# A change to a kernel

A Trainium2 kernel in raw Bass. Each change is traced through the code before it is run; then its result is given, and at the end why.

## The inputs

From the reference program:

~~~python
kernel_name = 'mk_conv_seq_d2_conv_nchw96_r4_8a7427'
~~~

The reference program's inputs, by name, type and shape:

~~~text
x: float32 [32, 24, 56, 56]
L0_conv_conv_w: float32 [24, 1, 7, 7]
L0_conv_conv_b: float32 [24]
L0_conv_ln_g: float32 [24]
L0_conv_ln_b: float32 [24]
L0_conv_w1: float32 [24, 96]
L0_conv_b1: float32 [96]
L0_conv_w2: float32 [96, 24]
L0_conv_b2: float32 [24]
L0_conv_layer_scale: float32 [24, 1, 1]
L1_conv_fc1_w: float32 [24, 24]
L1_conv_fc1_b: float32 [24]
L1_conv_fc1_s: float32 [24]
L1_conv_fc1_t: float32 [24]
L1_conv_ew: float32 [48, 48]
L1_conv_eb: float32 [48]
L1_conv_es: float32 [48]
L1_conv_et: float32 [48]
L1_conv_fc2_w: float32 [24, 48]
L1_conv_fc2_b: float32 [24]
L1_conv_fc2_s: float32 [24]
L1_conv_fc2_t: float32 [24]
~~~

## The kernel

This version passes the check below.

~~~python
import concourse.bass as bass
import concourse.mybir as mybir
from contextlib import ExitStack
B, C, HW = 32, 24, 56
F = 4 * C
O = 2 * C
KS = 7
PAD = KS // 2
WS = 8
NN = WS * WS
NB = 8
IMG = HW * HW
CHAN = C * IMG
G = 4
Q = B // (2 * G)
SR = WS
L = SR * HW
NS = HW // SR
NI = Q * NS
NSTEP = 2 * NI
WX = HW // WS
NBLK = 4
LB = L // NBLK
NU = NI * WX
GR = 64 + O
W2 = HW // 2
NSH = (KS + 1) // 2
NCB = 4
ICH = B // 2
KC = 64 + HW
ZL = 2 * HW - 1
NEG = -16384.0
NY = 3
AHEAD = 4
NX = 3
COLS = {}
_at = 0
for _name, _n in (("center", 128), ("mean4", G), ("norm4", G), ("ident", 128), ("negi", NN), ("row_j", 1),
                  ("keep", 1), ("one", 1), ("side", 2),
                  ("w1", F), ("w2", 32), ("ls_row", 32), ("ln_g", 1), ("ln_b", 1), ("b1", 1), ("b2", 1), ("ls", 1),
                  ("conv_b", C),
                  ("fc1", 128), ("s1", 1), ("b1f", 1), ("t1", 1),
                  ("edge_p", G * O), ("edge_a", O), ("edge_b", O), ("edge_t", O), ("es_row", O),
                  ("fc2", 64), ("s2_row", 64), ("s2", 1), ("b2f", 1), ("t2", 1)):
    COLS[_name] = (_at, _n)
    _at += _n
NCOL = _at
def build(nc, x, zfilt, params, out):
    F32, BF, U16 = mybir.dt.float32, mybir.dt.bfloat16, mybir.dt.uint16
    ALU, ACT = mybir.AluOpType, mybir.ActivationFunctionType
    ctx = ExitStack()
    with ctx:
        def sb(name, shape, dt=F32):
            return ctx.enter_context(nc.sbuf_tensor(name, shape, dt))
        def sem(name):
            return ctx.enter_context(nc.semaphore(name))
        def at_least(eng, s, count):
            if isinstance(count, int) and count <= 0:
                return
            eng.wait_ge(s, count)
        conv_d = nc.dram_tensor("conv_d", (C, 2, HW, B, W2), F32, kind="Internal").ap()
        x1_d = nc.dram_tensor("x1_d", (NI, G, 2 * C, L), F32, kind="Internal").ap()
        idx_d = nc.dram_tensor("idx_d", (2 * WX, 2, NN, 2, 2 * NB), U16, kind="Internal").ap()
        par = sb("par", [128, NCOL])
        def P(name):
            a, n = COLS[name]
            return par[:, a:a + n]
        toep = [sb(f"toep{i}", [KC, NSH, KC]) for i in range(NCB)]
        xrows = sb("xrows", [128, NCB, B, HW + 2 * PAD])
        xrow = [xrows[:, i, :, :] for i in range(NCB)]
        flat = xrows[:, :, :, :].rearrange("p n b w -> p (n b w)")
        NBUF = 4
        NH = 4
        ht = sb("ht", [128, NBUF, L])
        xt = sb("xt", [128, NBUF, L])
        x1o = sb("x1o", [128, NBUF, L])
        sq = sb("sq", [128, L])
        hcs = sb("hcs", [128, NBUF, L])
        ve = sb("ve", [LB, NBLK * G])
        rs = sb("rs", [LB, NBLK * G])
        rse = sb("rse", [LB, 2, NBLK, G, 32])
        cvo = [t[0:KC, 2 * i:2 * i + 2, :].rearrange("p a l -> p (a l)") for t in (x1o, hcs) for i in range(2)]
        hn = sb("hn", [128, 2, L])
        gl = flat[0:F, 0:2 * G * L].rearrange("p (k g l) -> p k g l", k=2, g=G)
        hr = flat[:, 2 * G * L:(2 * G + 2 * NH) * L].rearrange("p (a l) -> p a l", l=L)
        w1g = sb("w1g", [128, F])
        w2s = sb("w2s", [F, 32])
        b1s = sb("b1s", [F, 1])
        b2s = sb("b2s", [128, 1])
        mhalf = sb("mhalf", [128, WX * G])
        c1 = sb("c1", [128, 1])
        wp = sb("wp", [128, G, O])
        wq = sb("wq", [128, O])
        ws = sb("ws", [128, O])
        f2 = sb("f2", [128, 2, 64])
        c2 = sb("c2", [128, 1])
        identb = sb("identb", [128, 128], BF)
        nidentb = sb("nidentb", [128, 128], BF)
        negb = sb("negb", [128, G, NN], BF)
        x1t = ht[:, :, :].rearrange("p (b u) l -> p b u l", b=2)
        x1r = xt[:, :, :].rearrange("p (b u) l -> p b u l", b=2)
        outs = x1o[:, :, :].rearrange("p (b u) l -> p b u l", b=2)
        yb = sb("yb", [128, NY, WX, 2, NN])
        xc = sb("xc", [128, WX, 2, NN])
        xa = sb("xa", [128, 2, WX, 2, 2, NN])
        rnt = sb("rnt", [128, WX, 2, NN])
        xs = sb("xs", [128, 2, WX, 2, NN])
        sq2 = sb("sq2", [128, 2 * L])
        nv = sb("nv", [128, WX * G])
        hsq = sb("hsq", [128, WX * G])
        rn = sb("rn", [128, WX * G])
        rne = sb("rne", [128, WX, G, 32])
        t8 = sb("t8", [128, 2, G, NB])
        idx = sb("idx", [128, NX, G, NB], U16)
        idxb = sb("idxb", [128, NX, NN, G, NB], U16)
        onehot = sb("onehot", [128, 2, NN, G, NB], BF)
        pb = sb("pb", [128, 3, 3, G, O], BF)
        pf = sb("pf", [128, 2, G * O])
        rest = sb("rest", [128, G * O])
        gel = sb("gel", [GR, 2, G, NN, NB])
        top = sb("top", [GR, 2, G, NN])
        og = sb("og", [GR, 2, G, WX, NN])
        bank = ctx.enter_context(nc.psum_tensor("bank", [128, 8, 512], F32))
        par_in, zeroed, mhalf_set = sem("par_in"), sem("zeroed"), sem("mhalf_set")
        ready, lnb_dot, edge_set = sem("ready"), sem("lnb_dot"), sem("edge_set")
        conv_in = [sem(f"conv_in{i}") for i in range(NCB)]
        conv_dup, conv_zeroed, toep_zeroed = sem("conv_dup"), sem("conv_zeroed"), sem("toep_zeroed")
        conv_mm = sem("conv_mm")
        conv_evac_a, conv_evac_v = sem("conv_evac_a"), sem("conv_evac_v")
        conv_out = [sem(f"conv_out{i}") for i in range(NCB)]
        h_in = [sem(f"h_in{i}") for i in range(NH)]
        x_in = [sem(f"x_in{i}") for i in range(2)]
        x1_out = [sem(f"x1_out{i}") for i in range(2)]
        ctr_d, var_d, mm1_d, mm2_d = sem("ctr_d"), sem("var_d"), sem("mm1_d"), sem("mm2_d")
        sq_d, gelu_d, ve_d, pow_d, hn_d, x1_dn = (sem("sq_d"), sem("gelu_d"), sem("ve_d"), sem("pow_d"), sem("hn_d"),
                                                  sem("x1_dn"))
        hcs_d, rse_d, rb_d = sem("hcs_d"), sem("rse_d"), sem("rb_d")
        s = {}
        for name in ("fc1_mm", "y_done", "ysq_done", "norm_mm", "nv_done", "rn_done", "hrn_done", "rne_done", "rn_mm", "rnt_done",
                     "xa_done", "xs_done", "dist_mm", "p_mm", "hi_done", "pf_done", "rest_done", "mid_done", "lo_done",
                     "t8_done", "idx_done", "onehot_done", "gat_mm", "self_mm", "selfg_done", "gel_done", "top_done",
                     "og_done", "fc2_mm", "fin_done"):
            s[name] = sem("g_" + name)
        x1t_in = [sem(f"x1t_in{i}") for i in range(2)]
        x1r_in = [sem(f"x1r_in{i}") for i in range(2)]
        final_out = [sem(f"final_out{i}") for i in range(2)]
        idx_out = sem("idx_out")
        idx_in = [sem(f"idx_in{i}") for i in range(NX)]
        CL = ICH * W2
        EARLY = (0, 2)
        EB = (0, 1, 5, 6)
        DB = 2
        MA, MB = 7, 4
        block = ctx.enter_context(nc.Block())
        @block.sync
        def _(sp):
            def load_channel(c, b):
                sp.dma_start(xrow[b][0:HW, :, PAD:PAD + HW], x[:, c, :, :].rearrange("b h w -> h b w")
                             ).then_inc(conv_in[b], 16)
                for pi, po, s0, kx0 in ((0, 0, 0, 0), (1, 1, 0, 0), (1, 0, 0, 1), (0, 1, 1, 1)):
                    src = zfilt[c, kx0:KS, 0:HW]
                    n = (KS - kx0 + 1) // 2
                    band = bass.AP(tensor=src.tensor, offset=src.offset, ap=[[1, HW], [2 * ZL, n], [1, HW]])
                    sp.dma_start(toep[b][64 * pi:64 * pi + HW, s0:s0 + n, 64 * po:64 * po + HW], band
                                 ).then_inc(conv_in[b], 16)
            def store_channel(c, b):
                sp.wait_ge(conv_evac_a, c + 1)
                sp.wait_ge(conv_evac_v, c + 1)
                for p in range(2):
                    sp.dma_start(conv_d[c, p, :, :, :].rearrange("h b v -> h (b v)"), cvo[b][64 * p:64 * p + HW, :]
                                 ).then_inc(conv_out[b], 16)
            for b in range(NCB):
                sp.wait_ge(conv_zeroed, b + 1)
                sp.wait_ge(toep_zeroed, b + 1)
                load_channel(b, b)
                if b == 1:
                    sp.dma_start(par[:, :], params).then_inc(par_in, 16)
            with sp.Fori(0, C // NCB - 1) as j:
                for b in range(NCB):
                    sp.wait_ge(conv_mm, NCB * j + (b + 1))
                    load_channel(NCB * j + (NCB + b), b)
                    store_channel(NCB * j + b, b)
            for b in range(NCB):
                store_channel(C - NCB + b, b)
            for b in range(NCB):
                sp.wait_ge(conv_out[b], 32 * (C // NCB))
            sp.wait_ge(zeroed, 1)
            def load_h(i, b):
                q, st = i // NS, i % NS
                at_least(sp, ctr_d, 2 * (i - (NH - 1)))
                for g in range(G):
                    sp.dma_start(hr[32 * g:32 * g + C, 2 * b:2 * b + 2, :].rearrange("c a l -> c (a l)").rearrange(
                                     "c (p h w) -> c p h w", p=2, w=2 * W2),
                                 conv_d[:, :, bass.ds((NS - 1) * SR - SR * st, SR), bass.ds(8 * q + 2 * g, 2), :].rearrange(
                                     "c p h u v -> c p h (u v)")).then_inc(h_in[b], 16)
            def load_x(i, b):
                q, st = i // NS, i % NS
                at_least(sp, x1_dn, 2 * (i - 1))
                for g in range(G):
                    sp.dma_start(xt[32 * g:32 * g + C, 2 * b:2 * b + 2, :],
                                 x[bass.ds(8 * q + 2 * g, 2), :, bass.ts(st, SR), :].rearrange("u c h w -> c u (h w)")
                                 ).then_inc(x_in[b], 16)
            def store_x1(i, b):
                sp.wait_ge(x1_dn, 2 * (i + 1))
                for g in range(G):
                    sp.dma_start(x1_d[i, g, :, :].rearrange("(u c) l -> c u l", u=2),
                                 x1o[32 * g:32 * g + C, 2 * b:2 * b + 2, :]).then_inc(x1_out[b], 16)
            for b in range(2):
                load_h(b, b)
            for b in range(2):
                load_x(b, b)
            for b in range(2, NH):
                load_h(b, b)
            with sp.Fori(0, NI // NH - 1) as j:
                for b in range(NH):
                    load_h(NH * j + (b + NH), b)
                    store_x1(NH * j + b, b % 2)
                    load_x(NH * j + (b + 2), b % 2)
            for b in range(2):
                store_x1(NI - 4 + b, b)
                load_x(NI - 2 + b, b)
            def load_iter(i, b):
                at_least(sp, s["fc1_mm"], 2 * (i - 1))
                for g in range(G):
                    sp.dma_start(x1t[32 * g:32 * g + C, b, :, :],
                                 x1_d[i, g, :, :].rearrange("(u c) l -> c u l", u=2)).then_inc(x1t_in[b], 16)
            def load_res(i, b):
                at_least(sp, s["fin_done"], 2 * (i - 1))
                for p in range(2):
                    sp.dma_start(x1r[64 * p:64 * p + 2 * C, b, :, :], x1_d[i, p:G:2, :, :].rearrange("a c l -> c a l")
                                 ).then_inc(x1r_in[b], 16)
            def store_iter(i, b):
                q, st = i // NS, i % NS
                sp.wait_ge(s["fin_done"], 2 * (i + 1))
                for p in range(2):
                    for u in range(2):
                        dst = out[bass.ds(8 * q + (2 * p + u), 2, 4), :, bass.ts(st, SR), :]
                        sp.dma_start(dst.rearrange("a c h w -> c a (h w)"), outs[64 * p + C * u:64 * p + C * u + C, b, :, :]
                                     ).then_inc(final_out[b], 16)
            def pass_idx(m):
                k, r = m % NX, m % (2 * WX)
                sp.wait_ge(s["idx_done"], G * (m + 1))
                for p in range(2):
                    sp.dma_start(idx_d[r, :, :, p, :].rearrange("u i e -> i u e"),
                                 idx[NN * p:NN * p + NN, k, :, :].rearrange("p (u t) e -> p u (t e)", u=2)
                                 ).then_inc(idx_out, 16)
                sp.wait_ge(idx_out, 32 * (m + 1))
                for h in range(2):
                    half = idx_d[r, h, :, :, :]
                    spread = bass.AP(tensor=half.tensor, offset=half.offset, ap=[[0, NN], [1, NN * G * NB]])
                    sp.dma_start(idxb[NN * h:NN * h + NN, k, :, :, :].rearrange("p i s k -> p (i s k)"), spread
                                 ).then_inc(idx_in[k], 16)
            for b in range(2):
                sp.wait_ge(x1_out[b], 16 * G * (NI // 2 - 1))
                load_iter(b, b)
                store_x1(NI - 2 + b, b)
            for b in range(2):
                load_res(b, b)
            for b in range(2):
                sp.wait_ge(x1_out[b], 16 * G * (NI // 2))
            def sp_slot(n):
                i, wx = divmod(n, WX)
                if wx == 0 and i + 3 < NI:
                    load_iter(i + 3, (i + 3) % 2)
                if wx == 3 and i >= 1:
                    store_iter(i - 1, (i - 1) % 2)
                    if i + 1 < NI:
                        load_res(i + 1, (i + 1) % 2)
                if n + AHEAD < NU:
                    pass_idx(n + AHEAD)
            load_iter(2, 0)
            for n in range(AHEAD):
                pass_idx(n)
            for n in range(NU):
                sp_slot(n)
            store_iter(NI - 1, 1)
            for b in range(2):
                sp.wait_ge(final_out[b], 64 * (NI // 2))
        @block.gpsimd
        def _(pool):
            for b in range(NCB):
                nc.gpsimd.memset(xrow[b][:, :, :], 0.0).then_inc(conv_zeroed, 1)
            nc.gpsimd.memset(mhalf[:, :], -0.5).then_inc(mhalf_set, 1)
            nc.gpsimd.memset(rse[:, :, :, :, :], 0.0)
            nc.gpsimd.memset(rne[:, :, :, :], 1.0)
            for t in (ht, xt):
                last = nc.gpsimd.memset(t[:, :, :], 0.0)
            last.then_inc(zeroed, 1)
            pool.wait_ge(mhalf_set, 1)
            def inv_std(m):
                pool.wait_ge(ve_d, m + 1)
                at_least(pool, rse_d, m)
                nc.gpsimd.tensor_tensor(rs[:, :], ve[:, :], mhalf[0:LB, 0:NBLK * G], ALU.pow).then_inc(pow_d, 1)
            inv_std(0)
            with pool.Fori(1, NSTEP) as m:
                inv_std(m)
            def inv_norm(i):
                pool.wait_ge(s["nv_done"], i + 1)
                at_least(pool, s["rne_done"], i)
                nc.gpsimd.tensor_tensor(rn[:, :], nv[:, :], mhalf[:, :], ALU.pow).then_inc(s["rn_done"], 1)
            def scale_y(i, k):
                lo, hi = ((0, 4), (4, WX))[k]
                pool.wait_ge(s["rnt_done"], 2 * i + (k + 1))
                at_least(pool, s["xs_done"], 6 * (i - 1) + 3 * (k + 1))
                y = i % NY
                nc.gpsimd.tensor_tensor(xc[:, lo:hi, :, :].rearrange("p w u i -> p (w u i)"),
                                        rnt[:, lo:hi, :, :].rearrange("p w u i -> p (w u i)"),
                                        yb[:, y, lo:hi, :, :].rearrange("p w u i -> p (w u i)"), ALU.mult
                                        ).then_inc(s["xa_done"], 1)
            def split(m):
                part = pb[:, m % 3, :, :, :].rearrange("p t g o -> p t (g o)")
                pool.wait_ge(s["pf_done"], m + 1)
                at_least(pool, s["lo_done"], m)
                nc.gpsimd.tensor_tensor(rest[:, :], pf[:, m % 2, :], part[:, 0, :], ALU.subtract).then_inc(s["rest_done"], 1)
                pool.wait_ge(s["rest_done"], m + 1)
                nc.gpsimd.tensor_copy(part[:, 1, :], rest[:, :]).then_inc(s["mid_done"], 1)
                pool.wait_ge(s["mid_done"], m + 1)
                nc.gpsimd.tensor_tensor(part[:, 2, :], rest[:, :], part[:, 1, :], ALU.subtract).then_inc(s["lo_done"], 1)
            def pool_slot(n):
                i, wx = divmod(n, WX)
                if 0 <= n + 2 < NU:
                    split(n + 2)
                if wx == 5 and i + 2 < NI:
                    inv_norm(i + 2)
                if wx == 0 and i + 1 < NI:
                    scale_y(i + 1, 0)
                if wx == 1 and i + 1 < NI:
                    scale_y(i + 1, 1)
            inv_norm(0)
            for k in range(2):
                scale_y(0, k)
            for n in range(-2, NU):
                pool_slot(n)
        @block.scalar
        def _(act):
            act.wait_ge(par_in, 16)
            def conv_leave(j, b):
                act.wait_ge(conv_mm, NCB * j + (b + 1))
                at_least(act, conv_out[b], 32 * j)
                nc.scalar.activation(cvo[b][:, 0:CL], bank[0:KC, 2 * b, 0:CL], ACT.Identity,
                                     bias=P("conv_b")[0:KC, bass.ds(NCB * j + b, 1)], scale=1.0
                                     ).then_inc(conv_evac_a, 1)
            for b in range(NCB):
                conv_leave(0, b)
            with act.Fori(1, C // NCB) as j:
                for b in range(NCB):
                    conv_leave(j, b)
            def square(m, r):
                act.wait_ge(ctr_d, m + 1)
                nc.scalar.activation(sq[:, :], bank[:, 0, 0:L], ACT.Square).then_inc(sq_d, 1)
                at_least(act, hn_d, m - NBUF + 1)
                nc.scalar.copy(hcs[:, r % NBUF, :], bank[:, 0, 0:L]).then_inc(hcs_d, 1)
            def gelu(m, r):
                at_least(act, mm2_d, m - 1)
                for g in range(G):
                    act.wait_ge(mm1_d, G * m + (g + 1))
                    nc.scalar.activation(gl[:, r % 2, g, :], bank[0:F, 3 + g, 0:L], ACT.Gelu, bias=b1s[:, 0:1],
                                         scale=1.0).then_inc(gelu_d, 1)
            act.wait_ge(ready, 1)
            act.wait_ge(zeroed, 1)
            for m in range(3):
                square(m, m)
            for m in range(NBUF):
                square(m + 3, m + 3)
                gelu(m, m)
            with act.Fori(1, NSTEP // NBUF - 1) as j:
                for r in range(NBUF):
                    square(NBUF * j + (r + 3), r + 3)
                    gelu(NBUF * j + r, r)
            def make_y(i, u, where):
                act.wait_ge(s["fc1_mm"], 2 * i + (u + 1))
                nc.scalar.activation(yb[:, i % NY, :, u, :], bank[:, where, 0:L].rearrange("p (w i) -> p w i", w=WX),
                                     ACT.Identity, bias=c1[:, 0:1],
                                     scale=P("s1")).then_inc(s["y_done"], 1)
            def square_y(i):
                act.wait_ge(s["y_done"], 2 * (i + 1))
                nc.scalar.activation(sq2[:, :], yb[:, i % NY, :, :, :].rearrange("p w u i -> p (w u i)"), ACT.Square
                                     ).then_inc(s["ysq_done"], 1)
            def take_norm(i, k, where):
                lo, hi = ((0, 4), (4, WX))[k]
                act.wait_ge(s["rn_mm"], 2 * i + (k + 1))
                nc.scalar.copy(rnt[:, lo:hi, :, :].rearrange("p w u i -> p (w u i)"),
                               bank[:, where, 0:(hi - lo) * 2 * NN]).then_inc(s["rnt_done"], 1)
            def stationary(i, k):
                lo, hi = ((0, 4), (4, WX))[k]
                act.wait_ge(s["xa_done"], 2 * i + (k + 1))
                nc.scalar.activation(xs[:, i % 2, lo:hi, :, :].rearrange("p w u i -> p (w u i)"),
                                     xc[:, lo:hi, :, :].rearrange("p w u i -> p (w u i)"), ACT.Identity,
                                     bias=P("one"), scale=P("keep")).then_inc(s["xs_done"], 1)
            def one_side(i, k, t):
                lo, hi = ((0, 4), (4, WX))[k]
                act.wait_ge(s["xa_done"], 2 * i + (k + 1))
                nc.scalar.activation(xa[:, i % 2, lo:hi, :, t, :].rearrange("p w u i -> p (w u) i"),
                                     xc[:, lo:hi, :, :].rearrange("p w u i -> p (w u) i"), ACT.Copy,
                                     scale=P("side")[:, t:t + 1]).then_inc(s["xs_done"], 1)
            def self_gelu(i, x):
                act.wait_ge(s["self_mm"], G * i + (x + 1))
                nc.scalar.activation(og[:, i % 2, x, :, :].rearrange("p w i -> p (w i)"),
                                     bank[0:GR, (MA, MB)[x % 2], 0:L], ACT.Gelu).then_inc(s["selfg_done"], 1)
            def leave_p(m):
                act.wait_ge(s["p_mm"], m + 1)
                nc.scalar.copy(pb[:, m % 3, 0, :, :].rearrange("p g o -> p (g o)"), bank[:, 3, 0:G * O]
                               ).then_inc(s["hi_done"], 1)
                at_least(act, s["lo_done"], m - 1)
                act.wait_ge(s["hi_done"], m + 1)
                nc.scalar.copy(pf[:, m % 2, :], bank[:, 3, 0:G * O]).then_inc(s["pf_done"], 1)
            def edge_gelu(n, k, t):
                act.wait_ge(s["gat_mm"], G * n + (t + 1))
                if t == 0:
                    at_least(act, s["top_done"], n - 1)
                nc.scalar.activation(gel[:, k, t, :, :].rearrange("p i k -> p (i k)"), bank[0:GR, EB[t], :], ACT.Gelu
                                     ).then_inc(s["gel_done"], 1)
            def act_slot(n):
                i, wx = divmod(n, WX)
                k = n % 2
                gather = n >= 0
                if gather:
                    for t in range(G):
                        edge_gelu(n, k, t)
                if 0 <= n + 2 < NU:
                    leave_p(n + 2)
                if wx == 0 and i + 1 < NI:
                    take_norm(i + 1, 0, MA)
                if wx == 0 and i + 2 < NI:
                    make_y(i + 2, 0, MB)
                if wx == 1 and i + 1 < NI:
                    take_norm(i + 1, 1, MA)
                    stationary(i + 1, 0)
                if wx == 2 and i + 1 < NI:
                    one_side(i + 1, 0, 0)
                    one_side(i + 1, 0, 1)
                if wx == 3 and i >= 0 and i + 2 < NI:
                    make_y(i + 2, 1, MA)
                if wx == 3 and i + 1 < NI:
                    stationary(i + 1, 1)
                if wx == 4 and i + 2 < NI:
                    square_y(i + 2)
                if wx == 4 and i + 1 < NI:
                    self_gelu(i + 1, 0)
                if wx == 5 and i + 1 < NI:
                    self_gelu(i + 1, 1)
                    one_side(i + 1, 1, 0)
                    one_side(i + 1, 1, 1)
                if wx == 6 and i + 1 < NI:
                    self_gelu(i + 1, 2)
                    self_gelu(i + 1, 3)
            for m in range(NSTEP - NBUF, NSTEP):
                if m + 3 < NSTEP:
                    square(m + 3, m + 3)
                gelu(m, m)
                if m == NSTEP - 3:
                    for u in range(2):
                        make_y(0, u, EARLY[u])
                    square_y(0)
            for k in range(2):
                take_norm(0, k, EARLY[k])
            stationary(0, 0)
            one_side(0, 0, 0)
            one_side(0, 0, 1)
            make_y(1, 0, MB)
            make_y(1, 1, MA)
            for n in range(-AHEAD, NU):
                act_slot(n)
        @block.vector
        def _(dve):
            for b in range(NCB):
                nc.vector.memset(toep[b][:, :, :], 0.0).then_inc(toep_zeroed, 1)
            nc.vector.memset(bank[:, 0:7, L:512], 0.0)
            def duplicate(j, b):
                dve.wait_ge(conv_in[b], 80 * (j + 1))
                nc.vector.tensor_copy(xrow[b][64:64 + HW, :, 0:HW + 2 * PAD - 1], xrow[b][0:HW, :, 1:HW + 2 * PAD]
                                      ).then_inc(conv_dup, 1)
            def conv_leave(j, b):
                dve.wait_ge(conv_mm, NCB * j + (b + 1))
                at_least(dve, conv_out[b], 32 * j)
                nc.vector.tensor_scalar(cvo[b][:, CL:2 * CL], bank[0:KC, 2 * b + 1, 0:CL],
                                        P("conv_b")[0:KC, bass.ds(NCB * j + b, 1)], None, ALU.add
                                        ).then_inc(conv_evac_v, 1)
            for b in range(NCB):
                duplicate(0, b)
            dve.wait_ge(par_in, 16)
            conv_leave(0, 0)
            def conv_round(j):
                for b in range(NCB):
                    duplicate(j, b)
                    if b < NCB - 1:
                        conv_leave(j - 1, b + 1)
                    else:
                        conv_leave(j, 0)
            conv_round(1)
            with dve.Fori(2, C // NCB) as j:
                conv_round(j)
            for b in range(1, NCB):
                conv_leave(C // NCB - 1, b)
            dve.wait_ge(lnb_dot, 1)
            nc.vector.tensor_tensor(b1s[:, :], bank[0:F, 6, 0:1], P("b1")[0:F, :], ALU.add)
            nc.vector.tensor_scalar(w1g[:, :], P("w1"), P("ln_g"), None, ALU.mult)
            nc.vector.tensor_tensor(w2s[:, :], P("w2")[0:F, :], P("ls_row")[0:F, :], ALU.mult)
            nc.vector.tensor_tensor(b2s[:, :], P("b2"), P("ls"), ALU.mult)
            nc.vector.scalar_tensor_tensor(c1[:, :], P("b1f"), P("s1"), P("t1"), ALU.mult, ALU.add)
            esb = P("es_row").unsqueeze(1).broadcast_to([128, G, O])
            nc.vector.tensor_tensor(wp[:, :, :], P("edge_p").rearrange("p (s o) -> p s o", o=O), esb, ALU.mult)
            nc.vector.tensor_tensor(wq[:, :], P("edge_a"), P("edge_b"), ALU.subtract)
            nc.vector.tensor_tensor(ws[:, :], P("edge_a"), P("es_row"), ALU.mult).then_inc(edge_set, 1)
            dve.wait_ge(edge_set, 1)
            nc.vector.tensor_tensor(wq[:, :], wq[:, :], P("es_row"), ALU.mult)
            nc.vector.tensor_tensor(ws[:, :], ws[:, :], P("edge_t"), ALU.add).then_inc(edge_set, 1)
            dve.wait_ge(edge_set, 2)
            nc.vector.tensor_tensor(wq[:, :], wq[:, :], P("edge_t"), ALU.add)
            nc.vector.tensor_tensor(f2[:, 0, :], P("fc2"), P("s2_row"), ALU.mult)
            for k in range(2):
                nc.vector.tensor_tensor(f2[:, 1, C * k:C * (k + 1)], P("fc2")[:, C * (1 - k):C * (2 - k)],
                                        P("s2_row")[:, C * (1 - k):C * (2 - k)], ALU.mult)
            nc.vector.tensor_tensor(f2[:, 1, 2 * C:64], P("fc2")[:, 2 * C:64], P("s2_row")[:, 2 * C:64], ALU.mult)
            nc.vector.scalar_tensor_tensor(c2[:, :], P("b2f"), P("s2"), P("t2"), ALU.mult, ALU.add)
            nc.vector.tensor_copy(identb[:, :], P("ident"))
            nc.vector.tensor_scalar(nidentb[:, :], P("ident"), -1.0, None, ALU.mult)
            nc.vector.tensor_copy(negb[:, :, :], P("negi").unsqueeze(1).broadcast_to([128, G, NN])).then_inc(ready, 1)
            dve.wait_ge(ready, 1)
            dve.wait_ge(zeroed, 1)
            def add_eps(m):
                dve.wait_ge(var_d, m + 1)
                at_least(dve, pow_d, m)
                nc.vector.tensor_scalar(ve[:, :], bank[0:LB, 2, 0:NBLK * G], 1e-5, None, ALU.add).then_inc(ve_d, 1)
            def spread_std(m, r):
                dve.wait_ge(pow_d, m + 1)
                at_least(dve, rb_d, m - 1)
                nc.vector.tensor_copy(rse[:, r % 2, :, :, 0:C].rearrange("p k g c -> p (k g) c"),
                                      rs[:, :].unsqueeze(2).broadcast_to([LB, NBLK * G, C])).then_inc(rse_d, 1)
            def normalise(m, r):
                dve.wait_ge(rb_d, m + 1)
                dve.wait_ge(hcs_d, m + 1)
                at_least(dve, mm1_d, G * (m - 1))
                nc.vector.tensor_tensor(hn[:, r % 2, :], bank[:, 1, 0:L], hcs[:, r % NBUF, :], ALU.mult
                                        ).then_inc(hn_d, 1)
            def residual(m, r, old):
                dve.wait_ge(mm2_d, m + 1)
                dve.wait_ge(x_in[r % NBUF // 2], 16 * G * (old + 1))
                at_least(dve, x1_out[r % NBUF // 2], 16 * G * old)
                nc.vector.scalar_tensor_tensor(x1o[:, r % NBUF, :], bank[:, 7, 0:L], b2s[:, 0:1],
                                               xt[:, r % NBUF, :], ALU.add, ALU.add).then_inc(x1_dn, 1)
            def mlp_slot(m, r, old, first=False):
                end = NSTEP if isinstance(m, int) else 1 << 30
                now = m if isinstance(m, int) else 0
                if now + 1 < end:
                    normalise(m + 1, r + 1)
                if not first:
                    residual(m - 1, (r - 1) % NBUF, old)
                if now + 2 < end:
                    spread_std(m + 2, r)
                if now + 3 < end:
                    add_eps(m + 3)
            add_eps(0)
            spread_std(0, 0)
            add_eps(1)
            spread_std(1, 1)
            normalise(0, 0)
            add_eps(2)
            for m in range(NBUF):
                mlp_slot(m, m, 0, first=m == 0)
            mlp_slot(NBUF, 0, 0)
            with dve.Fori(1, NSTEP // NBUF - 1) as j:
                for r in range(1, NBUF + 1):
                    mlp_slot(NBUF * j + r, r, j)
            def norms(i, bk=MA):
                dve.wait_ge(s["norm_mm"], i + 1)
                at_least(dve, s["rn_done"], i)
                nc.vector.tensor_scalar(nv[:, :], bank[:, bk, 0:WX * G], 1e-24, None, ALU.max)
                nc.vector.tensor_scalar(hsq[:, :], bank[:, bk, 0:WX * G], -0.5, None, ALU.mult).then_inc(s["nv_done"], 1)
            def spread_norm(i):
                dve.wait_ge(s["rn_done"], i + 1)
                at_least(dve, s["rn_mm"], 2 * i)
                nc.vector.tensor_tensor(hsq[:, :], hsq[:, :], rn[:, :], ALU.mult).then_inc(s["hrn_done"], 1)
                nc.vector.tensor_copy(rne[:, :, :, 0:C].rearrange("p w g c -> p (w g) c"),
                                      rn[:, :].unsqueeze(2).broadcast_to([128, WX * G, C]))
                dve.wait_ge(s["hrn_done"], i + 1)
                nc.vector.tensor_tensor(rne[:, :, :, C].rearrange("p w g -> p (w g)"), hsq[:, :], rn[:, :], ALU.mult
                                        ).then_inc(s["rne_done"], 1)
            def dist_of(t):
                return bank[:, DB, NN * t:NN * t + NN]
            def top8(m):
                for t in range(G):
                    nc.vector.max(t8[:, m % 2, t, :], dist_of(t)).then_inc(s["t8_done"], 1)
            def find8(m):
                for t in range(G):
                    nc.vector.max_index(idx[:, m % NX, t, :], t8[:, m % 2, t, :], dist_of(t)).then_inc(s["idx_done"], 1)
            def make_onehot(m):
                dve.wait_ge(idx_in[m % NX], 32 * (m // NX + 1))
                nc.vector.tensor_scalar(onehot[:, m % 2, :, :, :].rearrange("p i s k -> p (i s k)"),
                                        idxb[:, m % NX, :, :, :].rearrange("p i s k -> p (i s k)"), P("row_j"), None,
                                        ALU.is_equal).then_inc(s["onehot_done"], 1)
            def reduce(n, k):
                dve.wait_ge(s["gel_done"], G * (n + 1))
                nc.vector.tensor_reduce(top[:, k, :, :], gel[:, k, :, :, :], axis=mybir.AxisListType.X, op=ALU.max
                                        ).then_inc(s["top_done"], 1)
            def with_self(n, k, i, wx, b):
                dve.wait_ge(s["top_done"], n + 1)
                if wx == 0:
                    dve.wait_ge(s["selfg_done"], G * (i + 1))
                here = og[:, b, :, wx, :]
                nc.vector.tensor_tensor(here, here, top[:, k, :, :], ALU.max).then_inc(s["og_done"], 1)
            def final(i, b, old, a):
                dve.wait_ge(s["fc2_mm"], 2 * (2 * i + (a + 1)))
                if a == 0:
                    dve.wait_ge(x1r_in[b], 32 * (old + 1))
                    at_least(dve, final_out[b], 64 * old)
                nc.vector.scalar_tensor_tensor(outs[:, b, a, :], bank[:, MB, 0:L], c2[:, 0:1], x1r[:, b, a, :],
                                               ALU.add, ALU.add).then_inc(s["fin_done"], 1)
            def dve_slot(n):
                i, wx = divmod(n, WX)
                k = n % 2
                if n >= 1:
                    reduce(n - 1, 1 - k)
                if wx == 5 and i + 2 < NI:
                    norms(i + 2)
                if wx == 2 and i >= 1:
                    final(i - 1, (i - 1) % 2, (i - 1) // 2, 0)
                if wx == 3 and i >= 1:
                    final(i - 1, (i - 1) % 2, (i - 1) // 2, 1)
                if -1 <= n < NU - 1:
                    make_onehot(n + 1)
                if n >= 1:
                    with_self(n - 1, 1 - k, (n - 1) // WX, (n - 1) % WX, (n - 1) // WX % 2)
                if wx == 6 and i + 2 < NI:
                    spread_norm(i + 2)
                if n + AHEAD < NU:
                    dve.wait_ge(s["dist_mm"], n + AHEAD + 1)
                    top8(n + AHEAD)
                    dve.wait_ge(s["t8_done"], G * (n + AHEAD + 1))
                    find8(n + AHEAD)
            for m in range(NSTEP - NBUF + 1, NSTEP):
                mlp_slot(m, m % NBUF, (m - 1) // NBUF)
                if m == NSTEP - 2:
                    norms(0, EARLY[0])
            spread_norm(0)
            residual(NSTEP - 1, NBUF - 1, NSTEP // NBUF - 1)
            for n in range(-AHEAD, 0):
                dve_slot(n)
            for b in range(2):
                dve.wait_ge(x1_out[b], 16 * G * (NI // 2))
            for n in range(NU):
                dve_slot(n)
            reduce(NU - 1, (NU - 1) % 2)
            with_self(NU - 1, (NU - 1) % 2, NI - 1, WX - 1, (NI - 1) % 2)
            for a in range(2):
                final(NI - 1, (NI - 1) % 2, (NI - 1) // 2, a)
        @block.tensor
        def _(pe):
            mm = nc.tensor.matmul
            def conv_channel(j, b):
                pe.wait_ge(conv_dup, NCB * j + (b + 1))
                at_least(pe, conv_evac_a, NCB * j + (b - NCB + 1))
                at_least(pe, conv_evac_v, NCB * j + (b - NCB + 1))
                for sh in range(NSH):
                    for ch in range(2):
                        last = mm(bank[0:KC, 2 * b + ch, 0:CL].rearrange("p (b v) -> p b v", v=W2), toep[b][:, sh, :],
                                  xrow[b][0:KC, ICH * ch:ICH * (ch + 1), 2 * sh:2 * sh + HW - 1:2],
                                  start=sh == 0, stop=sh == NSH - 1)
                last.then_inc(conv_mm, 1)
            for b in range(NCB):
                conv_channel(0, b)
            with pe.Fori(1, C // NCB) as j:
                for b in range(NCB):
                    conv_channel(j, b)
            pe.wait_ge(par_in, 16)
            pe.wait_ge(conv_evac_v, C)
            pe.wait_ge(conv_evac_a, C)
            mm(bank[0:F, 6, 0:1], P("w1")[0:C, :], P("ln_b")[0:C, :], start=True, stop=True).then_inc(lnb_dot, 1)
            pe.wait_ge(ready, 1)
            pe.wait_ge(zeroed, 1)
            def centre(m, r, old):
                b = r // 2 % NH
                pe.wait_ge(h_in[b], 16 * G * (old + 1))
                at_least(pe, hcs_d, m)
                mm(bank[:, 0, 0:L].rearrange("c (h v p) -> c h v p", p=2, v=W2), P("center"),
                   hr[:, 2 * b:2 * b + 2, :].rearrange("c a l -> c (a l)").rearrange(
                       "c (p h u v) -> c u h v p", p=2, u=2, v=W2)[:, r % 2, ::-1, :, :], start=True, stop=True
                   ).then_inc(ctr_d, 1)
            def variance(m):
                pe.wait_ge(sq_d, m + 1)
                at_least(pe, ve_d, m)
                for k in range(NBLK):
                    last = mm(bank[0:LB, 2, G * k:G * k + G], sq[:, LB * k:LB * k + LB], P("mean4"), start=True, stop=True)
                last.then_inc(var_d, 1)
            def turn_std(m, r):
                pe.wait_ge(rse_d, m + 1)
                at_least(pe, hn_d, m)
                for k in range(NBLK):
                    last = mm(bank[:, 1, LB * k:LB * k + LB], rse[:, r % 2, k, :, :].rearrange("p g c -> p (g c)"),
                              P("ident")[0:LB, 0:LB], start=True, stop=True)
                last.then_inc(rb_d, 1)
            def expand(m, r):
                pe.wait_ge(hn_d, m + 1)
                for g in range(G):
                    at_least(pe, gelu_d, G * (m - 1) + (g + 1))
                    mm(bank[0:F, 3 + g, 0:L], w1g[32 * g:32 * g + C, :], hn[32 * g:32 * g + C, r % 2, :], start=True,
                       stop=True).then_inc(mm1_d, 1)
            def contract(m, r):
                at_least(pe, x1_dn, m)
                pe.wait_ge(gelu_d, G * (m + 1))
                for g in range(G):
                    last = mm(bank[32 * g:32 * g + 32, 7, 0:L], w2s[:, :], gl[:, r % 2, g, :], start=True, stop=True)
                last.then_inc(mm2_d, 1)
            def mlp_slot(m, r, j, first=False):
                end = NSTEP if isinstance(m, int) else 1 << 30
                now = m if isinstance(m, int) else 0
                expand(m, r)
                if now + 1 < end:
                    turn_std(m + 1, r + 1)
                if not first:
                    contract(m - 1, r - 1)
                if now + 3 < end:
                    variance(m + 3)
                if now + 4 < end:
                    centre(m + 4, r + 4, j + (r + 4) // (2 * NH))
            for m in range(3):
                centre(m, m, 0)
                variance(m)
            turn_std(0, 0)
            centre(3, 3, 0)
            for m in range(2 * NH):
                mlp_slot(m, m, 0, first=m == 0)
            with pe.Fori(1, NSTEP // (2 * NH) - 1) as j:
                for r in range(2 * NH):
                    mlp_slot(2 * NH * j + r, r, j)
            def fc1(i, u, where):
                if u == 0:
                    pe.wait_ge(x1t_in[i % 2], 64 * (i // 2 + 1))
                    at_least(pe, s["selfg_done"], G * (i - 1))
                else:
                    at_least(pe, s["rnt_done"], 2 * i)
                mm(bank[:, where, 0:L].rearrange("p (w r c) -> p w r c", w=WX, c=WS), P("fc1"),
                   x1t[:, i % 2, u, :].rearrange("p (r w c) -> p w r c", w=WX, c=WS), start=True, stop=True
                   ).then_inc(s["fc1_mm"], 1)
            def norm(i, where):
                pe.wait_ge(s["ysq_done"], i + 1)
                at_least(pe, s["selfg_done"], G * (i - 1) + 1)
                for w in range(WX):
                    last = mm(bank[:, where, G * w:G * w + G], sq2[:, 128 * w:128 * w + 128], P("norm4"), start=True,
                              stop=True)
                last.then_inc(s["norm_mm"], 1)
            def turn_norm(i, k, where):
                if k == 0:
                    pe.wait_ge(s["rne_done"], i + 1)
                    at_least(pe, s["selfg_done"], G * i)
                elif where == MA:
                    pe.wait_ge(s["rnt_done"], 2 * i + 1)
                lo, hi = ((0, 4), (4, WX))[k]
                for w in range(lo, hi):
                    last = mm(bank[:, where, 128 * (w - lo):128 * (w - lo) + 128],
                              rne[:, w, :, :].rearrange("p g c -> p (g c)"), P("ident"), start=True, stop=True)
                last.then_inc(s["rn_mm"], 1)
            def self_terms(i, q):
                if q == 0:
                    pe.wait_ge(s["y_done"], min(2 * (i + 2), 2 * NI))
                    pe.wait_ge(s["rnt_done"], 2 * (i + 1))
                    at_least(pe, s["fin_done"], 2 * (i - 1))
                else:
                    pe.wait_ge(s["nv_done"], min(i + 2, NI))
                    pe.wait_ge(s["selfg_done"], G * i + 2)
                for u in range(2):
                    for x in (2 * q, 2 * q + 1):
                        h = u ^ (x % 2)
                        last = mm(bank[64 * h:64 * h + O, (MA, MB)[x % 2], 0:L], ws[32 * x:32 * x + C + 1, :],
                                  yb[32 * x:32 * x + C + 1, i % NY, :, u, :], start=True, stop=True)
                        if u == 1:
                            last.then_inc(s["self_mm"], 1)
            def fc2(i, a):
                if a == 0:
                    pe.wait_ge(s["og_done"], WX * (i + 1))
                    pe.wait_ge(s["y_done"], min(2 * (i + 3) + 1, 2 * NI))
                    pe.wait_ge(s["selfg_done"], G * min(i + 2, NI))
                else:
                    pe.wait_ge(s["fin_done"], 2 * i + 1)
                for p in range(2):
                    mm(bank[64 * p:64 * p + 64, MB, 0:L], f2[0:GR, p, :],
                       og[:, i % 2, 2 * a + p, :, :].rearrange("p w (r c) -> p r w c", c=WS), start=True, stop=True
                       ).then_inc(s["fc2_mm"], 1)
            def dist(m, i, b, wx):
                if wx == 0:
                    pe.wait_ge(s["xs_done"], 6 * i + 3)
                if wx == 4:
                    pe.wait_ge(s["xs_done"], 6 * i + 6)
                at_least(pe, s["idx_done"], G * m)
                mm(bank[:, DB, 0:G * NN], identb[:, :], negb[:, :, :].rearrange("p t i -> p (t i)"), start=True, stop=False,
                   skip_group_check=True)
                for u in range(2):
                    for p in range(2):
                        last = mm(bank[64 * p:64 * p + NN, DB, 2 * NN * u:2 * NN * u + 2 * NN],
                                  xs[64 * p:64 * p + 64, b, wx, u, :],
                                  xa[64 * p:64 * p + 64, b, wx, u, :, :].rearrange("p t i -> p (t i)"),
                                  start=False, stop=True, skip_group_check=True)
                last.then_inc(s["dist_mm"], 1)
            def project(m, i, b, wx):
                if wx == 0:
                    pe.wait_ge(s["y_done"], 2 * (i + 1))
                at_least(pe, s["pf_done"], m)
                mm(bank[:, 3, 0:G * O], yb[:, b, wx, :, :].rearrange("p u i -> p (u i)"),
                   wp[:, :, :].rearrange("p g o -> p (g o)"), start=True, stop=False, skip_group_check=True
                   ).then_inc(s["p_mm"], 1)
            def node(n, b, wx):
                at_least(pe, s["gel_done"], G * n)
                for u in range(2):
                    for g in range(G):
                        h = u ^ (g % 2)
                        mm(bank[64 * h:64 * h + O, EB[g], :], wq[32 * g:32 * g + C + 1, :],
                           yb[32 * g:32 * g + C + 1, b, wx, u, :].unsqueeze(2).broadcast_to([C + 1, NN, NB]),
                           start=True, stop=False, skip_group_check=True)
            def gather(n, k, a):
                if a == 0:
                    pe.wait_ge(s["lo_done"], n + 1)
                    pe.wait_ge(s["onehot_done"], n + 1)
                for part in range(3):
                    for g in (2 * a, 2 * a + 1):
                        for u in range(2):
                            h = u ^ (g % 2)
                            last = mm(bank[64 * h:64 * h + O, EB[g], :], pb[64 * u:64 * u + NN, n % 3, part, g, :],
                                      onehot[64 * u:64 * u + NN, k, :, g, :], start=False, stop=part == 2,
                                      skip_group_check=True)
                        if part == 2:
                            last.then_inc(s["gat_mm"], 1)
            def pe_slot(n):
                i, wx = divmod(n, WX)
                k = n % 2
                i2, wx2 = divmod(n + 2, WX)
                i3, wx3 = divmod(n + AHEAD, WX)
                gath, ahead2, aheadx = n >= 0, 0 <= n + 2 < NU, n + AHEAD < NU
                if gath:
                    node(n, i % NY, wx)
                if gath:
                    gather(n, k, 0)
                    gather(n, k, 1)
                if wx == 0 and i + 1 < NI:
                    turn_norm(i + 1, 0, MA)
                if wx == 1 and i + 1 < NI:
                    turn_norm(i + 1, 1, MA)
                if wx == 5 and i + 2 < NI:
                    norm(i + 2, MA)
                if aheadx:
                    dist(n + AHEAD, i3, i3 % 2, wx3)
                if ahead2:
                    project(n + 2, i2, i2 % NY, wx2)
                if wx == 0 and i + 2 < NI:
                    fc1(i + 2, 0, MB)
                if wx == 1 and i >= 1:
                    fc2(i - 1, 0)
                if wx == 2 and i >= 1:
                    fc2(i - 1, 1)
                if wx == 3 and i >= 0 and i + 2 < NI:
                    fc1(i + 2, 1, MA)
                if wx == 4 and i + 1 < NI:
                    self_terms(i + 1, 0)
                if wx == 6 and i + 1 < NI:
                    self_terms(i + 1, 1)
            for m in range(NSTEP - 2 * NH, NSTEP):
                mlp_slot(m, m % (2 * NH), m // (2 * NH))
                if m == NSTEP - 3:
                    pe.wait_ge(hcs_d, NSTEP)
                    pe.wait_ge(ve_d, NSTEP)
                    for u in range(2):
                        fc1(0, u, EARLY[u])
                if m == NSTEP - 2:
                    norm(0, EARLY[0])
            contract(NSTEP - 1, NSTEP - 1)
            for k in range(2):
                turn_norm(0, k, EARLY[k])
            fc1(1, 0, MB)
            pe.wait_ge(x1_dn, NSTEP)
            fc1(1, 1, MA)
            for n in range(-AHEAD, NU):
                pe_slot(n)
            for a in range(2):
                fc2(NI - 1, a)
def kernel(**inputs):
    import numpy as np
    import concourse.bacc as bacc
    from concourse import mybir as mb
    from concourse.bass_utils import run_bass_kernel_spmd
    a = {k: np.asarray(v) for k, v in inputs.items()}
    par = np.zeros((128, NCOL), np.float32)
    def P(name):
        at, n = COLS[name]
        return par[:, at:at + n]
    for g in range(G):
        r = slice(32 * g, 32 * g + C)
        P("center")[r, r] = np.eye(C) - 1.0 / C
        P("mean4")[r, g] = 1.0 / C
        P("norm4")[r, g] = 1.0
    P("ident")[:] = np.eye(128)
    for u in range(2):
        r = slice(NN * u, NN * u + NN)
        P("negi")[r] = NEG * np.eye(NN)
        P("row_j")[r, 0] = np.arange(NN)
    w1, w2 = a["L0_conv_w1"], a["L0_conv_w2"]
    fc1, ew, fc2 = a["L1_conv_fc1_w"], a["L1_conv_ew"], a["L1_conv_fc2_w"]
    for g in range(G):
        r = slice(32 * g, 32 * g + C)
        P("w1")[r] = w1
        for name, v in (("ln_g", "L0_conv_ln_g"), ("ln_b", "L0_conv_ln_b"), ("b2", "L0_conv_b2"),
                        ("ls", "L0_conv_layer_scale"), ("s1", "L1_conv_fc1_s"), ("b1f", "L1_conv_fc1_b"),
                        ("t1", "L1_conv_fc1_t")):
            P(name)[r, 0] = a[v].reshape(C)
        P("t1")[32 * g + C, 0] = 1.0
        P("fc1")[r, r] = fc1.T
        e = 32 * g + C
        at_g = g * O
        P("edge_p")[r, at_g:at_g + O] = ew[:, C:].T
        P("edge_a")[r], P("edge_b")[r] = ew[:, :C].T, ew[:, C:].T
        P("edge_a")[e], P("edge_t")[e] = a["L1_conv_eb"], a["L1_conv_et"]
        P("keep")[r, 0], P("one")[e, 0] = 1.0, 1.0
        P("side")[32 * g:32 * g + 32, g % 2] = 1.0
    P("w2")[0:F, 0:C] = w2
    P("b1")[0:F, 0] = a["L0_conv_b1"]
    P("ls_row")[:, 0:C] = a["L0_conv_layer_scale"].reshape(1, C)
    P("conv_b")[:] = a["L0_conv_conv_b"].reshape(1, C)
    P("es_row")[:] = a["L1_conv_es"].reshape(1, O)
    for k in range(2):
        r = slice(64 * k, 64 * k + O)
        P("fc2")[r, C * k:C * (k + 1)] = fc2.T
        P("s2_row")[:, C * k:C * (k + 1)] = a["L1_conv_fc2_s"].reshape(1, C)
        for h in range(2):
            r = slice(64 * h + C * k, 64 * h + C * (k + 1))
            for name, v in (("s2", "L1_conv_fc2_s"), ("b2f", "L1_conv_fc2_b"), ("t2", "L1_conv_fc2_t")):
                P(name)[r, 0] = a[v]
    z = np.zeros((C, KS, ZL), np.float32)
    z[:, :, HW - 1 - PAD:HW + PAD] = a["L0_conv_conv_w"].reshape(C, KS, KS).transpose(0, 2, 1)
    nc = bacc.Bacc("TRN2", target_bir_lowering=False, num_devices=1)
    arrays = {"x": np.ascontiguousarray(a["x"]), "zfilt": z, "params": par}
    args = [nc.dram_tensor("in_" + n, v.shape, mb.dt.float32, kind="ExternalInput").ap() for n, v in arrays.items()]
    args.append(nc.dram_tensor("out0", (B, C, HW, HW), mb.dt.float32, kind="ExternalOutput").ap())
    build(nc, *args)
    res = run_bass_kernel_spmd(nc, [{"in_" + n: v for n, v in arrays.items()}], core_ids=[0])
    return res.results[0]["out0"]
~~~

## The check

Each version is built for the chip and then run in the instruction-level simulator with its race detector on. The run must end, and the outputs must be finite and agree with the reference within bounds. A version can fail by a data race, a semaphore race, a deadlock, NaN or inf, wrong values, a read of memory that it has not written, or a refusal by the build. The simulator fills memory that was never written with NaN and refuses most reads of bytes that still belong to an earlier tile. The race detector takes semaphore waits and drains, with what follows from them, as order. Queue order serves between TensorE's matmuls and transposes, except in the row-tile case below; on another engine it does not order a compute instruction's write after an earlier compute instruction's read, whatever the distance. It also counts as data races, when nothing orders them, two engines on one PSUM bank and 32-partition quadrant, reads included; two matmuls from different row tiles of one tiling mode into one bank and quadrant; and two Pool instructions in which different Q7 cores both read or both write the same 16 partitions, the cores being counted from each operand's start partition. A wait on an engine's compute instruction covers its earlier compute instructions. Most reads of SBUF or PSUM bytes last written under another tensor's name are refused, padding included.

## Change 1, to the kernel above

~~~diff
--- before.py
+++ after.py
@@ -237,19 +237,12 @@
                         dst = out[bass.ds(8 * q + (2 * p + u), 2, 4), :, bass.ts(st, SR), :]
                         sp.dma_start(dst.rearrange("a c h w -> c a (h w)"), outs[64 * p + C * u:64 * p + C * u + C, b, :, :]
                                      ).then_inc(final_out[b], 16)
-            def pass_idx(m):
-                k, r = m % NX, m % (2 * WX)
+            def send_idx(m):
                 sp.wait_ge(s["idx_done"], G * (m + 1))
                 for p in range(2):
-                    sp.dma_start(idx_d[r, :, :, p, :].rearrange("u i e -> i u e"),
-                                 idx[NN * p:NN * p + NN, k, :, :].rearrange("p (u t) e -> p u (t e)", u=2)
+                    sp.dma_start(idx_d[m % (2 * WX), :, :, p, :].rearrange("u i e -> i u e"),
+                                 idx[NN * p:NN * p + NN, m % NX, :, :].rearrange("p (u t) e -> p u (t e)", u=2)
                                  ).then_inc(idx_out, 16)
-                sp.wait_ge(idx_out, 32 * (m + 1))
-                for h in range(2):
-                    half = idx_d[r, h, :, :, :]
-                    spread = bass.AP(tensor=half.tensor, offset=half.offset, ap=[[0, NN], [1, NN * G * NB]])
-                    sp.dma_start(idxb[NN * h:NN * h + NN, k, :, :, :].rearrange("p i s k -> p (i s k)"), spread
-                                 ).then_inc(idx_in[k], 16)
             for b in range(2):
                 sp.wait_ge(x1_out[b], 16 * G * (NI // 2 - 1))
                 load_iter(b, b)
@@ -267,10 +260,10 @@
                     if i + 1 < NI:
                         load_res(i + 1, (i + 1) % 2)
                 if n + AHEAD < NU:
-                    pass_idx(n + AHEAD)
+                    send_idx(n + AHEAD)
             load_iter(2, 0)
             for n in range(AHEAD):
-                pass_idx(n)
+                send_idx(n)
             for n in range(NU):
                 sp_slot(n)
             store_iter(NI - 1, 1)
@@ -316,8 +309,17 @@
                 nc.gpsimd.tensor_copy(part[:, 1, :], rest[:, :]).then_inc(s["mid_done"], 1)
                 pool.wait_ge(s["mid_done"], m + 1)
                 nc.gpsimd.tensor_tensor(part[:, 2, :], rest[:, :], part[:, 1, :], ALU.subtract).then_inc(s["lo_done"], 1)
+            def spread_idx(m):
+                pool.wait_ge(idx_out, 32 * (m + 1))
+                for h in range(2):
+                    half = idx_d[m % (2 * WX), h, :, :, :]
+                    spread = bass.AP(tensor=half.tensor, offset=half.offset, ap=[[0, NN], [1, NN * G * NB]])
+                    nc.gpsimd.dma_start(idxb[NN * h:NN * h + NN, m % NX, :, :, :].rearrange("p i s k -> p (i s k)"), spread
+                                 ).then_inc(idx_in[m % NX], 16)
             def pool_slot(n):
                 i, wx = divmod(n, WX)
+                if n + AHEAD < NU:
+                    spread_idx(n + AHEAD)
                 if 0 <= n + 2 < NU:
                     split(n + 2)
                 if wx == 5 and i + 2 < NI:
@@ -329,7 +331,7 @@
             inv_norm(0)
             for k in range(2):
                 scale_y(0, k)
-            for n in range(-2, NU):
+            for n in range(-AHEAD, NU):
                 pool_slot(n)
         @block.scalar
         def _(act):
~~~

### Trace

1. Hunks in order.
   - Hunk 1 (sync): `pass_idx` becomes `send_idx`. It keeps the `idx_done` wait and the two DMAs `idx` to `idx_d` that increment `idx_out`. It loses `sp.wait_ge(idx_out, 32 * (m + 1))` and the two spreading DMAs into `idxb`.
   - Hunk 2 (sync): the calls are renamed in `sp_slot` and in the `range(AHEAD)` prologue.
   - Hunk 3 (Pool): a new `spread_idx(m)` waits on `idx_out` for 32(m+1), then issues two DMAs `idx_d` to `idxb` that increment `idx_in[m % NX]`. `pool_slot` calls it first.
   - Hunk 4 (Pool): the loop starts at -4 instead of -2.

2. Legality of the moved DMA. The source is DRAM with steps `[[0, 64], [1, 2048]]`, uint16. The destination is 64 SBUF partitions by 2048 elements of the same dtype. There is no cast, transpose or PSUM, so a DMA issued from Pool may do this. Shapes and indices equal the old ones: 14 slots in `idx_d`, 3 in `idxb`. No memory grows. `idx_in` is now incremented only by these Pool DMAs, 32 per m.

3. Does the added Pool work deadlock? Pool slot -4 waits for send 0, which needs `find8(0)` in DVE slot -4. Before that Pool has done `inv_norm(0)` and both `scale_y(0, k)`, of which `inv_norm(0)` and `scale_y(0, 0)` are what `dist(0)` needs through `xs_done` 3. Slot -3 needs `find8(1)`, which follows `dist(1)` and no later Pool work. Slot -2 runs `spread_idx(2)` before `split(0)` and `inv_norm(1)`. `find8(2)` is in DVE slot -2 after `norms(1)`, which needs `norm_mm` 2, `ysq_done` 2 and `rn_done` 1, none of them from the later Pool work. Slot -1 needs `find8(3)`, which follows `spread_norm(1)` and so `rn_done` 2, given by Pool slot -2. That precedes it.

4. Middle trip of the same question, n = 7i + 3. `spread_idx(n+4)` needs `dist(n+4)`, which waits for `xs_done` 6(i+1)+3. This comes from `scale_y(i+1, 0)` in Pool slot wx = 0, earlier. `gather(n)` needs `lo_done` n+1, from Pool slot n-2. DVE `final(i-1, ..., 1)` needs `fc2_mm` from PE slot wx = 2. At wx = 6 `spread_norm` needs `inv_norm` from Pool slot wx = 5. Last trip: n + 4 < NU fails for the last four slots on SP, Pool and DVE alike, so 32·NU increments meet NU waits. No cycle appears.

5. Reuse of `idxb[m % 3]`. The reader before spread m is `make_onehot(m-3)`. DVE slot n runs `make_onehot(n+1)` and then `find8(n+4)`, so `idx_done` 4(m+1) covers `make_onehot(m-3)`. Spread m is behind `idx_out` 32(m+1). Sends 0..m-1 give only 32m, so at least one DMA of send m or later must have completed, and it was issued after that `idx_done` wait. This write after read is therefore ordered by `sp.wait_ge(s["idx_done"], G * (m + 1))`.

6. Which waits left with the removed block? SP used to block on `idx_out` 32(m+1) before reaching `pass_idx(m+1)`. So exactly two DMAs were ever outstanding on `idx_out`, and the total 32(m+1) meant both had landed. Now SP goes on after issuing the two sends of m, and only `idx_done` 4(m+2) stands before the sends of m+1. Does anything in that chain imply that sends m have finished?

7. Chain for m = 0. `find8(1)` runs in DVE slot -3. It waits for `t8_done` 8 and `dist_mm` 2, and `dist(1)` waits for `idx_done` 4. DVE slots -4, -3 and -2 contain no `make_onehot`, because the guard is `-1 <= n`. So none of them waits on `idx_in` or `idx_out`. SP may issue sends 0a, 0b, then 1a, 1b, then 2a, 2b, with 0a or 0b still in flight. Send 3 follows `make_onehot(0)`, which waits for `idx_in[0]` 32.

8. Pool's first wait is `idx_out` >= 32. Each send adds 16, and all go onto one semaphore. The value 32 can be reached by 0a+0b, or by 0a+1a, or by partial counts of several. Do the sends complete in issue order because they share the SP queue? The Trainium skill, in its DMA page, says completion is not FIFO per issuing engine. It says that two DMAs in flight on one semaphore can satisfy the wait meant for the first before the first has landed. No line closes this.

9. Middle trip, m = 20. `find8(21)` is in DVE slot 17, behind `make_onehot(18)` with its `idx_in[0]` wait. That proves spread 18 and, by the intended counts, sends through 18. Sends 19 and 20 may still be open when send 21 is issued. The Pool wait for 32·21 = 672 can therefore be met with increments of send 21 while one of send 20 is missing. The hazard recurs on most steady trips.

10. Consequence in data. `spread_idx(0)` reads `idx_d[0, h]`, all of which needs both 0a and 0b, since p splits each half. If the wait is met by 1a, that DRAM read races with the write of 0b. The same missing guarantee weakens the reuse of `idx[:, m % NX]` by `find8(m+3)`, which relied on sends m having been read out. These data hazards all stem from the ambiguous count.

11. `idx_in[k]` is different. Spread m+3 cannot be issued before some DMA of send m+3 completes (step 5), hence after `find8(m+3)` and after the wait in `make_onehot(m)`. So its two increments do not mix with those of m. Three semaphores suffice there, while `idx_out` is a single one with up to three sends outstanding.

12. Weighing. Operands are legal and no cycle of waits was found. The fault is Pool's `wait_ge(idx_out, 32 * (m + 1))`, which increments of different sends can meet because SP no longer waits between them. It is met at the first spread and exists by construction, while the data race on `idx_d` follows from it. The forecast is a semaphore race report on `idx_out`. A data race report on `idx_d` is the next most likely outcome, and a pass is possible only if same-queue completions are treated as ordered.

Verdict before the run: it fails with a semaphore race (chance of passing: 10 in 100).

### Result

The version failed with a semaphore race.

~~~text
SemaphoreRace: Pool (I-1749) waits for semaphore $177 idx_out >= 32, which can be met by SP (I-784) (incremented it to 16), SP (I-785) (incremented it to 32) and also by SP (I-785) (incremented it to 32), SP (I-787) (incremented it to 48): on hardware the wait may pass after either.
~~~

## Trying a fix

Step 8 found it. Pool I-1749 is the wait of `spread_idx(0)` for `idx_out` >= 32; SP I-784 and I-785 raise it to 32, but I-785 and I-787 can also meet it. One semaphore per `m % NX` keeps concurrent sends' counts apart and leaves Pool issuing the spreads.

~~~diff
--- before.py
+++ after.py
@@ -145,5 +145,5 @@
         x1r_in = [sem(f"x1r_in{i}") for i in range(2)]
         final_out = [sem(f"final_out{i}") for i in range(2)]
-        idx_out = sem("idx_out")
+        idx_out = [sem(f"idx_out{i}") for i in range(NX)]
         idx_in = [sem(f"idx_in{i}") for i in range(NX)]
         CL = ICH * W2
@@ -243,5 +243,5 @@
                     sp.dma_start(idx_d[m % (2 * WX), :, :, p, :].rearrange("u i e -> i u e"),
                                  idx[NN * p:NN * p + NN, m % NX, :, :].rearrange("p (u t) e -> p u (t e)", u=2)
-                                 ).then_inc(idx_out, 16)
+                                 ).then_inc(idx_out[m % NX], 16)
             for b in range(2):
                 sp.wait_ge(x1_out[b], 16 * G * (NI // 2 - 1))
@@ -311,5 +311,5 @@
                 nc.gpsimd.tensor_tensor(part[:, 2, :], rest[:, :], part[:, 1, :], ALU.subtract).then_inc(s["lo_done"], 1)
             def spread_idx(m):
-                pool.wait_ge(idx_out, 32 * (m + 1))
+                pool.wait_ge(idx_out[m % NX], 32 * (m // NX + 1))
                 for h in range(2):
                     half = idx_d[m % (2 * WX), h, :, :, :]
~~~

Send m+3 follows `find8(m+3)`, after `make_onehot(m)` in DVE slot m-1, which waits for spread m. So it follows Pool's wait for send m, and its increments cannot stand in. The same chain frees `idx[:, m % NX]` and, fourteen sends later, `idx_d`. The risks are two more semaphores and a hidden deadlock in Pool's new slots; neither shows in the printed order, so a pass is likely. Chance of passing: 91 in 100.

The patched version passed the check.

The run confirms that the message is gone and that no later fault stops this version in the simulator; the patched version was not run on a chip. The patch cures the fault: on each of the three semaphores, the next pair of increments comes after Pool's wait for the previous pair. It costs two more semaphores and keeps what the change set out to do: SP still sends ahead without a wait on `idx_out`, and Pool still issues the spreads. `idx_in` already rotates by `m % NX`.

## Why change 1 failed

Where a wait counts DMA increments that have to land first, as here on `idx_out`, an increment that the wait did not count is safe only when it is ordered after that wait or after the increments that the wait counted. By the Trainium skill's DMA page, sharing a queue supplies neither order. Before the change `sp.wait_ge(idx_out, 32 * (m + 1))` supplied the first, because SP issued the next pair only behind it.

A chip could be harmed too: the same page reports stale data from such sharing in one test program. This kernel on a chip: not run.

The trace in hindsight. The forecast was right. Steps 6 to 8 decided it: the lost wait, the DVE slots without `make_onehot`, and 32 met by mixed DMAs.

Step 5 is false in "at least one DMA of send m or later must have completed". Partial increments of several can supply the 32, as step 8 itself says; what follows is that one was issued, which is enough for its conclusion. Step 11 repeats the slip in "some DMA of send m+3 completes".

Step 6's "only `idx_done` 4(m+2) stands before the sends of m+1" holds in the prologue. Later, at wx = 0 `load_iter` can also wait on `fc1_mm`, and at wx = 3 `store_iter` and `load_res` on `fin_done`; none of these proves that the newest sends landed.

The check reports none of step 10's data hazards in the patched version. Its pass also bears out, for the simulator, the finding of steps 3 and 4 that the moved Pool work brings no deadlock.

To carry over. When the wait after a group of DMAs moves to another engine, check whether the issuing queue can now start the next group on the same semaphore with its increments ordered neither after that wait nor after the increments that it counts. If it can, count the groups in flight and compare them with the semaphores in rotation.
